# A change to a kernel

A Trainium2 kernel in Tile for eight cores. Each change is traced through the code before it is run; then its result is given, and at the end why.

## The reference

~~~python
import numpy as np
import jax
import jax.numpy as jnp
def _softmax(x, axis=-1):
    return jax.nn.softmax(x, axis=axis)
def _gelu(x):
    return jax.nn.gelu(x, approximate=True)
def _silu(x):
    return jax.nn.silu(x)
def _sigmoid(x):
    return jax.nn.sigmoid(x)
def _layernorm(x, axis=-1, eps=1e-05):
    m = jnp.mean(x, axis=axis, keepdims=True)
    v = jnp.var(x, axis=axis, keepdims=True)
    return (x - m) / jnp.sqrt(v + eps)
def _scatter_add(tgt, idx, src, axis=0):
    return tgt.at[idx].add(src)
def _segment_sum(src, seg, n):
    return jax.ops.segment_sum(src, seg, n)
kernel_name = 'mk_seq_postln_d1_jaxref_r8_803af0'
def setup_float32(seed: int=0):
    np.random.seed(seed)
    _w = jnp.asarray
    def _L0_attn_setup():
        import jax, jax.numpy as jnp
        import numpy as np
        NUM_HEADS = 16
        HIDDEN = 128
        HEAD_DIM = HIDDEN // NUM_HEADS
        def _rope_cos_sin(S, head_dim):
            inv = 1.0 / 10000.0 ** (jnp.arange(0, head_dim, 2, dtype=jnp.float32) / head_dim)
            t = jnp.arange(S, dtype=jnp.float32)
            ang = jnp.outer(t, inv)
            return (jnp.cos(ang), jnp.sin(ang))
        def _apply_rope(x, cos, sin):
            B, S, nh, hd = x.shape
            xr = x[..., 0::2]
            xi = x[..., 1::2]
            c = cos[None, :, None, :]
            s = sin[None, :, None, :]
            or_ = xr * c - xi * s
            oi_ = xr * s + xi * c
            return jnp.stack([or_, oi_], axis=-1).reshape(B, S, nh, hd)
        key = jax.random.key(0)
        k1, k2, k3, k4, k5 = jax.random.split(key, 5)
        std = 1.0 / np.sqrt(HIDDEN)
        return {'x': jax.random.normal(k1, (2, 256, HIDDEN), dtype=jnp.float32), 'wq': jax.random.normal(k2, (HIDDEN, HIDDEN), dtype=jnp.float32) * std, 'wk': jax.random.normal(k3, (HIDDEN, HIDDEN), dtype=jnp.float32) * std, 'wv': jax.random.normal(k4, (HIDDEN, HIDDEN), dtype=jnp.float32) * std, 'wo': jax.random.normal(k5, (HIDDEN, HIDDEN), dtype=jnp.float32) * std}
    _L0_attn_in = _L0_attn_setup()
    def _L0_ffn_setup():
        import jax, jax.numpy as jnp
        import numpy as np
        key = jax.random.key(0)
        kx, kw = jax.random.split(key)
        x = jax.random.normal(kx, (32, 512, 128), dtype=jnp.float32)
        weight = jax.random.normal(kw, (128, 128), dtype=jnp.float32) * 0.01
        return {'x': x, 'weight': weight}
    _L0_ffn_in = _L0_ffn_setup()
    _d = {'L0_attn_x': _L0_attn_in['x'], 'L0_attn_wq': _L0_attn_in['wq'], 'L0_attn_wk': _L0_attn_in['wk'], 'L0_attn_wv': _L0_attn_in['wv'], 'L0_attn_wo': _L0_attn_in['wo'], 'L0_ffn_weight': _L0_ffn_in['weight']}
    _x0 = _d['L0_attn_x']
    _d['L0_attn_x'] = jax.random.normal(jax.random.fold_in(jax.random.key(0), 1), (16, 512, 128), dtype=_x0.dtype)
    del _x0
    return _d
def reference_float32(L0_attn_x, L0_attn_wq, L0_attn_wk, L0_attn_wv, L0_attn_wo, L0_ffn_weight):
    def _L0_attn_ref(x, wq, wk, wv, wo):
        import jax, jax.numpy as jnp
        import numpy as np
        NUM_HEADS = 16
        HIDDEN = 128
        HEAD_DIM = HIDDEN // NUM_HEADS
        def _rope_cos_sin(S, head_dim):
            inv = 1.0 / 10000.0 ** (jnp.arange(0, head_dim, 2, dtype=jnp.float32) / head_dim)
            t = jnp.arange(S, dtype=jnp.float32)
            ang = jnp.outer(t, inv)
            return (jnp.cos(ang), jnp.sin(ang))
        def _apply_rope(x, cos, sin):
            B, S, nh, hd = x.shape
            xr = x[..., 0::2]
            xi = x[..., 1::2]
            c = cos[None, :, None, :]
            s = sin[None, :, None, :]
            or_ = xr * c - xi * s
            oi_ = xr * s + xi * c
            return jnp.stack([or_, oi_], axis=-1).reshape(B, S, nh, hd)
        B, S, H = x.shape
        nh, hd = (NUM_HEADS, HEAD_DIM)
        xq = jnp.einsum('bsh,oh->bso', x, wq).reshape(B, S, nh, hd)
        xk = jnp.einsum('bsh,oh->bso', x, wk).reshape(B, S, nh, hd)
        xv = jnp.einsum('bsh,oh->bso', x, wv).reshape(B, S, nh, hd)
        cos, sin = _rope_cos_sin(S, hd)
        xq = _apply_rope(xq.astype(jnp.float32), cos, sin).astype(x.dtype)
        xk = _apply_rope(xk.astype(jnp.float32), cos, sin).astype(x.dtype)
        scores = jnp.einsum('bqhd,bkhd->bhqk', xq, xk) / np.sqrt(hd)
        probs = jax.nn.softmax(scores.astype(jnp.float32), axis=-1).astype(xq.dtype)
        out = jnp.einsum('bhqk,bkhd->bqhd', probs, xv).reshape(B, S, nh * hd)
        return jnp.einsum('bso,ho->bsh', out, wo)
    def _L0_ffn_ref(x, weight):
        import jax, jax.numpy as jnp
        import numpy as np
        b_weight = jnp.sign(weight)
        return jnp.einsum('bsi,oi->bso', x, b_weight)
    x = L0_attn_x
    x = _layernorm(x + _L0_attn_ref(x, L0_attn_wq, L0_attn_wk, L0_attn_wv, L0_attn_wo), axis=-1)
    x = _layernorm(x + _L0_ffn_ref(x, L0_ffn_weight), axis=-1)
    return x
_drawn_inputs = setup_float32
def setup_float32(seed=0):
    import zlib
    import numpy as np
    out = dict(_drawn_inputs(seed))
    spreads = {}
    factors = {}
    for name, (base, spread) in spreads.items():
        noise = np.random.default_rng([zlib.crc32(name.encode()), seed]).standard_normal(out[name].shape)
        drawn = base * np.exp(spread * noise) if base else spread * noise
        out[name] = jnp.asarray(drawn.astype(out[name].dtype))
    for name, factor in factors.items():
        out[name] = (out[name] * factor).astype(out[name].dtype)
    return out
def setup_inputs():
    return {k: jnp.asarray(v).astype(jnp.bfloat16) for k, v in setup_float32(0).items()}
def reference(**inputs):
    out = reference_float32(**{k: v.astype(jnp.float32) for k, v in inputs.items()})
    return jax.tree.map(lambda v: v.astype(jnp.bfloat16), out)
~~~

## The kernel

This version passes the check below.

~~~python
from contextlib import ExitStack
import ml_dtypes
import numpy as np
import concourse.bass as bass
from concourse import mybir
F32 = mybir.dt.float32
BF16 = mybir.dt.bfloat16
I32 = mybir.dt.int32
ALU = mybir.AluOpType
ACTF = mybir.ActivationFunctionType
AX = mybir.AxisListType
ENG = mybir.EngineType
S = 512
H = 128
NH = 16
HD = 8
EPS = 1e-5
GRP = 3
EARLY = (2, 2, 2, 2)
SHORT = 38
WARM = (2,)
BLOCKS = [(0, 0, 256), (0, 256, 256), (1, 0, 256), (1, 256, 128), (1, 384, 96), (1, 480, 32)]
LAST = len(BLOCKS) - 1
NP = 16
LIMIT = 70.0
def input_shard_spec():
    return {"L0_attn_x": (("core_a", "core_b", "hbm"), None, None)}
def _consts():
    o = np.arange(128)
    inv = 1.0 / 10000.0 ** (np.arange(0, HD, 2, dtype=np.float32) / HD)
    ang = np.outer(inv[(o % HD) // 2], np.arange(S, dtype=np.float32))
    cos = np.cos(ang)
    sin = np.sin(ang) * np.where(o % 2 == 0, -1.0, 1.0)[:, None]
    kmask = np.zeros((128, 4), np.float32)
    hsum = np.zeros((128, NH), np.float32)
    for r in range(128):
        kmask[r, (r % 32) // 8] = 1.0
        hsum[r, r // 8] = 1.0
    bf = lambda v: np.ascontiguousarray(np.concatenate(v, axis=1).astype(ml_dtypes.bfloat16))
    return bf([cos[:, :256], sin[:, :256], kmask, hsum]), bf([cos[:, 256:], sin[:, 256:]])
def kernel(tc, ins, outs):
    nc = tc.nc
    x, wq, wk, wv, wo, wf = (ins[k] for k in ("L0_attn_x", "L0_attn_wq", "L0_attn_wk", "L0_attn_wv", "L0_attn_wo", "L0_ffn_weight"))
    out = outs[0]
    c0, c1 = _consts()
    c0_d = nc.inline_tensor(c0, "cst_0")
    c1_d = nc.inline_tensor(c1, "cst_1")
    scale = float(1.0 / np.sqrt(HD))
    with ExitStack() as es:
        cst = es.enter_context(tc.sbuf_pool(name="cst", bufs=1))
        work = es.enter_context(tc.sbuf_pool(name="work", bufs=2))
        pp = es.enter_context(tc.sbuf_pool(name="pp", bufs=NP))
        es.enter_context(tc.manual_schedule(engines={ENG.PE, ENG.Activation, ENG.DVE, ENG.SP, ENG.Pool}))
        c0_t = cst.tile([128, c0.shape[1]], BF16, name="c0_t")
        c1_t = cst.tile([128, c1.shape[1]], BF16, name="c1_t")
        w_t = {n: cst.tile([128, 128], BF16, name=f"w_{n}") for n in ("q", "k", "v", "o", "f")}
        x_t = cst.tile([128, 2, 4, H], BF16, name="x_t")
        x0 = x[0].rearrange("(p t) h -> p t h", t=4)
        nc.sync.dma_start(out=x_t[0:72, 0], in_=x0[0:72])
        nc.sync.dma_start(out=w_t["k"][:], in_=wk[:, :])
        nc.gpsimd.dma_start(out=w_t["q"][:], in_=wq[:, :])
        nc.sync.dma_start(out=c0_t[:], in_=c0_d[:, :])
        nc.sync.dma_start(out=x_t[72:128, 0], in_=x0[72:128])
        nc.sync.dma_start(out=c1_t[:], in_=c1_d[:, :])
        nc.sync.dma_start(out=x_t[:, 1], in_=x[1].rearrange("(p t) h -> p t h", t=4))
        nc.sync.dma_start(out=w_t["v"][:], in_=wv[:, :])
        nc.sync.dma_start(out=w_t["o"][:], in_=wo[:, :])
        nc.sync.dma_start(out=w_t["f"][:], in_=wf[:, :])
        tabs = [[c0_t[:, 0:256], c0_t[:, 256:512]], [c1_t[:, 0:256], c1_t[:, 256:512]]]
        kmask = c0_t[:, 512:516]
        hsum = c0_t[:, 516:532]
        ident_t = cst.tile([128, 128], BF16, name="ident_t")
        swap_t = cst.tile([128, 128], BF16, name="swap_t")
        ones_t = cst.tile([128, 128], BF16, name="ones_t")
        nhalf = cst.tile([128, 2], F32, name="nhalf")
        eps2 = cst.tile([128, 1], F32, name="eps2")
        slow = cst.tile([128, 256], mybir.dt.int16, name="slow")
        vpad = cst.tile([128, 2, 4, NH, 32], BF16, name="vpad")
        zero = cst.tile([128, 256], BF16, name="zero")
        ident, swap = ident_t[:], swap_t[:]
        one_t = cst.tile([128, 1], BF16, name="one_t")
        nc.vector.memset(one_t[:], 1.0)
        nc.vector.memset(ones_t[:], 1.0)
        nc.gpsimd.affine_select(out=ident_t[:], in_=ones_t[:], compare_op=ALU.is_equal, fill=0.0, base=0, pattern=[[-1, 128]], channel_multiplier=1)
        nc.scalar.preload_act_table_set("natural_log_exp_and_others")
        iv = ident_t[:].rearrange("p (i two) -> p i two", two=2)
        sv = swap_t[:].rearrange("p (i two) -> p i two", two=2)
        nc.vector.tensor_copy(out=sv[:, :, 0], in_=iv[:, :, 1])
        nc.vector.tensor_copy(out=sv[:, :, 1], in_=iv[:, :, 0])
        nc.gpsimd.memset(nhalf[:], -0.5)
        nc.gpsimd.memset(eps2[:], EPS * EPS)
        every = [cst.tile([min(128, qn), qn * 1024 // min(128, qn)], BF16, name=f"every{i}") for i, (_, _, qn) in enumerate(BLOCKS)]
        cc = es.enter_context(tc.collective(replica_groups=[list(range(8))], shared_outs=[e[:] for e in every], sems=len(BLOCKS)))
        vp = vpad[:].rearrange("p b k (g i) c -> p (b k) g i c", i=2)
        def ready_vpad(b):
            nc.gpsimd.memset(vpad[:, b], 0.0)
            nc.gpsimd.memset(vp[:, 4 * b:4 * b + 4, :, 0, 16:17], 1.0)
            nc.gpsimd.memset(vp[:, 4 * b:4 * b + 4, :, 1, 24:25], 1.0)
        ready_vpad(0)
        wT = cst.tile([128, 5, 128], BF16, name="wT")
        wT0 = cst.tile([128, 2, 128], BF16, name="wT0")
        nc.vector.memset(wT0[:], 0.0)
        xT = cst.tile([128, 2, S], BF16, name="xT")
        q_t = cst.tile([128, 2, S], BF16, name="q_t")
        k_t = cst.tile([128, 2, S], BF16, name="k_t")
        kz = cst.tile([128, 4, 2, S], BF16, name="kz")
        sq = cst.tile([128, 2, 2, S], BF16, name="sq")
        def mask(b, sl, a):
            nc.vector.tensor_scalar(kz[:, a, b, sl], k_t[:, b, sl], kmask[:, a:a + 1], None, ALU.mult)
        h0, h1, full = slice(0, 256), slice(256, 512), slice(0, 512)
        pools = ExitStack()
        pstb = pools.enter_context(tc.psum_pool(name="pstb", bufs=1, side="right"))
        with ExitStack() as first:
            pst = first.enter_context(tc.psum_pool(name="pst", bufs=1))
            wps = [pst.tile([128, 128], BF16, name=f"wps{i}") for i in range(2)]
            wpk = pst.tile([128, 128], BF16, name="wpk", tag="pj2")
            pj = {i: pstb.tile([128, 256], F32, name=f"pj{i}") for i in (3, 0, 1)}
            xh0 = [pstb.tile([128, 2, 64], BF16, name=f"xh{i}", tag=f"xh{i}") for i in range(2)]
            def busy(n, i=3):
                nc.tensor.matmul(pj[i][:, 0:n], lhsT=one_t[:].to_broadcast([128, 128]), rhs=one_t[:].to_broadcast([128, n]), start=True, stop=True, skip_group_check=True)
            for n in [256] * 8 + [192]:
                busy(n)
            def xT_dst(hf):
                return xT[:, 0, 256 * hf:256 * hf + 256].rearrange("h (p t) -> h t p", t=4)
            def proj(i, w):
                nc.tensor.matmul(pj[i][:], lhsT=w, rhs=xT[:, 0, h0], start=True, stop=True)
            for t in range(4):
                nc.tensor.transpose(xh0[t // 2][:, t % 2], x_t[0:64, 0, t], ident_t[0:64, 0:64])
            nc.tensor.transpose(wps[0][:], w_t["k"][:], swap)
            nc.tensor.transpose(wpk[:], w_t["k"][:], ident)
            nc.vector.tensor_copy(out=xT_dst(0)[:, 0:2], in_=xh0[0][:])
            nc.scalar.copy(out=xT_dst(0)[:, 2:4], in_=xh0[1][:])
            nc.tensor.transpose(wps[1][:], w_t["q"][:], swap)
            wpq = pstb.tile([128, 128], BF16, name="wpq", tag="xh0")
            nc.tensor.transpose(wpq[:], w_t["q"][:], ident)
            for m, src in ((1, wps[0]), (0, wpk)):
                nc.vector.tensor_copy(out=wT0[:, m].rearrange("h (j c) -> h j c", j=4)[:, :, 0:8], in_=src[:].rearrange("h (j c) -> h j c", j=4)[:, :, 0:8])
            busy(96)
            nc.vector.tensor_copy(out=wT[:, 3], in_=wps[1][:])
            nc.scalar.copy(out=wT[:, 2], in_=wpq[:])
            nc.scalar.copy(out=wT[:, 0], in_=wpk[:])
            proj(1, wT0[:, 1])
            proj(0, wT0[:, 0])
            proj(3, wT[:, 3])
            pj[2] = pst.tile([128, 256], F32, name="pj2", tag="pj2")
            proj(2, wT[:, 2])
            ev = work.tile([128, 3, 2, 256], BF16, name="ev")
            ta = work.tile([128, 3, 256], BF16, name="ta")
            tb = work.tile([128, 3, 256], BF16, name="tb")
            nc.scalar.copy(out=ev[:, 0, 0], in_=pj[0][:])
            nc.scalar.copy(out=ev[:, 1, 0], in_=pj[2][:])
            nc.scalar.copy(out=wT[:, 1], in_=wps[0][:])
            nc.vector.tensor_mul(tb[:, 0], pj[1][:], tabs[0][1])
            nc.vector.tensor_mul(tb[:, 1], pj[3][:], tabs[0][1])
            nc.vector.tensor_mul(ta[:, 0], ev[:, 0, 0], tabs[0][0])
            nc.vector.tensor_mul(ta[:, 1], ev[:, 1, 0], tabs[0][0])
            nc.vector.tensor_add(kz[:, 0, 0, h0], ta[:, 0], tb[:, 0])
            nc.vector.tensor_add(q_t[:, 0, h0], ta[:, 1], tb[:, 1])
            xh0 = [pstb.tile([128, 2, 64], BF16, name=f"xg{i}", tag=f"xh{i}") for i in range(2)]
            for t in range(4):
                nc.tensor.transpose(xh0[t // 2][:, t % 2], x_t[64:128, 0, t], ident_t[64:128, 64:128])
            nc.scalar.copy(out=xT_dst(1)[:, 0:2], in_=xh0[0][:])
            nc.scalar.copy(out=xT_dst(1)[:, 2:4], in_=xh0[1][:])
            proj(0, wT[:, 0])
            proj(1, wT[:, 1])
            nc.scalar.copy(out=ev[:, 2, 0], in_=pj[0][:])
            nc.scalar.copy(out=ev[:, 2, 1], in_=pj[1][:])
            nc.vector.tensor_mul(ta[:, 2], ev[:, 2, 0], tabs[0][0])
            nc.vector.tensor_mul(tb[:, 2], ev[:, 2, 1], tabs[0][1])
            nc.vector.tensor_add(k_t[:, 0, h0], ta[:, 2], tb[:, 2])
            mask(0, h0, 1)
        ready_vpad(1)
        nc.gpsimd.memset(zero[:], 0.0)
        nc.gpsimd.memset(slow[:], 0)
        ps0 = es.enter_context(tc.psum_pool(name="ps0", bufs=1))
        pools.close()
        ps1 = es.enter_context(tc.psum_pool(name="ps1", bufs=1))
        pacc = es.enter_context(tc.psum_pool(name="pacc", bufs=1))
        pm = es.enter_context(tc.psum_pool(name="pm", bufs=1))
        warm = list(WARM)
        def rope_half(dst, n, b, hf, bank):
            sl = (h0, h1)[hf]
            pa = bank([128, 2, 256], F32)
            for _ in range(warm.pop(0) if warm else 0):
                nc.tensor.matmul(pa[:].rearrange("p m c -> p (m c)"), lhsT=one_t[:].to_broadcast([128, 128]), rhs=one_t[:].to_broadcast([128, 512]), start=True, stop=True, skip_group_check=True)
            for m in range(2):
                nc.tensor.matmul(pa[:, m], lhsT=wT[:, n + m], rhs=xT[:, b, sl], start=True, stop=True, skip_group_check=True)
            t1 = work.tile([128, 2, 256], BF16, name="t1")
            for m in range(2):
                nc.vector.tensor_mul(t1[:, m], pa[:, m], tabs[hf][m])
            nc.vector.tensor_add(dst[:, b, sl], t1[:, 0], t1[:, 1])
        def square(eng, n, b):
            src = (q_t, k_t)[n]
            eng.tensor_tensor(out=sq[:, n, b], in0=src[:, b], in1=src[:, b], op=ALU.mult)
        def wv_t(bank):
            t = bank([128, 1024], BF16)
            nc.tensor.transpose(t[:, 0:128], w_t["v"][:], ident)
            nc.vector.tensor_copy(out=wT[:, 4], in_=t[:, 0:128])
        def x1_t(bank):
            t = bank([128, 1024], BF16)
            for i in range(4):
                nc.tensor.transpose(t[:, i * 128:(i + 1) * 128], x_t[:, 1, i], ident)
            nc.vector.tensor_copy(out=xT[:, 1].rearrange("h (p t) -> h t p", t=4), in_=t[:, 0:512].rearrange("h (t p) -> h t p", t=4))
        def vproj(b, bank):
            pv = bank([128, S], F32)
            for kt in range(4):
                nc.tensor.matmul(pv[:, kt * 128:(kt + 1) * 128], lhsT=xT[:, b, kt * 128:(kt + 1) * 128], rhs=wT[:, 4], start=True, stop=True, skip_group_check=True)
            for i in range(2):
                src = pv[:].rearrange("p (g i d) -> p g i d", i=2, d=8)[:, :, i]
                dst = vpad[:, b].rearrange("p k (g i) c -> p (k g) i c", i=2)[:, :, i, 8 * i:8 * i + 8]
                nc.vector.tensor_copy(out=dst, in_=src)
        r1 = cst.tile([128, 2, 128], BF16, name="r1")
        r2 = cst.tile([128, 2, 128], BF16, name="r2")
        mT = cst.tile([128, 128], BF16, name="mT")
        wop = cst.tile([128, 2, 4, 32], BF16, name="wop")
        mm = cst.tile([128, 128], BF16, name="mm")
        cen = cst.tile([128, 128], BF16, name="cen")
        def ffn_a():
            s1 = work.tile([128, 128], BF16, name="s1")
            s2 = work.tile([128, 128], BF16, name="s2")
            nc.gpsimd.tensor_single_scalar(s1[:], w_t["f"][:], 0.0, ALU.is_gt)
            nc.gpsimd.tensor_single_scalar(s2[:], w_t["f"][:], 0.0, ALU.is_lt)
            nc.gpsimd.tensor_tensor(out=s1[:], in0=s1[:], in1=s2[:], op=ALU.subtract)
            nc.gpsimd.memset(wop[:], 0.0)
            nc.gpsimd.tensor_copy(out=wop[:, :, :, 0:16], in_=w_t["o"][:].rearrange("h (j p c) -> h p j c", p=2, c=16))
            nc.gpsimd.tensor_tensor(out=mT[:], in0=s1[:], in1=ident, op=ALU.add)
        def ffn_b(bank):
            nc.gpsimd.tensor_scalar(cen[:], ident, -1.0 / 128.0, None, ALU.add)
            nc.gpsimd.tensor_scalar(r1[:, 1], ident, -1.0 / 128.0, float(np.sqrt(EPS)), ALU.add, ALU.mult)
            pt = bank([128, S], F32)
            nc.tensor.matmul(pt[:, 0:128], lhsT=mT[:], rhs=cen[:], start=True, stop=True)
            nc.vector.tensor_copy(out=mm[:], in_=pt[:, 0:128])
        def ffn_c(bank):
            pg = bank([128, S], F32)
            nc.tensor.matmul(pg[:, 0:128], lhsT=cen[:], rhs=mm[:], start=True, stop=True)
            nc.vector.tensor_copy(out=r1[:, 0], in_=pg[:, 0:128])
        def ffn_d(bank):
            ph = bank([128, S], F32)
            nc.tensor.matmul(ph[:, 0:256], lhsT=w_t["o"][:], rhs=r1[:].rearrange("p a c -> p (a c)"), start=True, stop=True)
            nc.vector.tensor_copy(out=r2[:].rearrange("p a c -> p (a c)"), in_=ph[:, 0:256])
        gst = {}
        def guard_a(bank):
            pn = bank([128, 2, 8, NH], F32)
            for n in range(2):
                for t in range(8):
                    nc.tensor.matmul(pn[:, n, t], lhsT=sq[:, n, t // 4, (t % 4) * 128:(t % 4 + 1) * 128], rhs=hsum, start=True, stop=True, skip_group_check=True)
            nm = work.tile([128, 2, NH], BF16, name="nm")
            nc.vector.tensor_reduce(out=nm[:], in_=pn[:].rearrange("p n t h -> p n h t"), axis=AX.X, op=ALU.max)
            gst["nm"] = nm
        def guard_b(bank):
            pt = bank([128, 2, 128], BF16)
            for n in range(2):
                nc.tensor.transpose(pt[0:NH, n], gst["nm"][:, n], ident)
            m2 = work.tile([128, 2], F32, name="m2")
            nc.vector.tensor_reduce(out=m2[0:NH], in_=pt[0:NH], axis=AX.X, op=ALU.max)
            m1 = work.tile([128, 1], F32, name="m1")
            big = work.tile([128, 1], BF16, name="big")
            nc.vector.tensor_tensor(out=m1[0:NH], in0=m2[0:NH, 0:1], in1=m2[0:NH, 1:2], op=ALU.mult)
            nc.vector.tensor_scalar(m1[0:NH], m1[0:NH], (LIMIT / scale) ** 2, None, ALU.is_le)
            nc.vector.tensor_scalar(big[0:NH], m1[0:NH], -1.0, 1.0, ALU.mult, ALU.add)
            gst["big"] = big
        flag = cst.tile([1, 1], I32, name="flag")
        def guard_c(bank):
            pf = bank([128, S], F32)
            nc.tensor.matmul(pf[0:1, 0:1], lhsT=gst["big"][0:NH], rhs=ones_t[0:NH, 0:1], start=True, stop=True)
            nc.vector.tensor_copy(out=flag[:], in_=pf[0:1, 0:1])
        def slow_softmax():
            onT_slow = cst.tile([128, 2, 2 * S], BF16, name="onT_slow")
            woT = cst.tile([128, 2, 128], BF16, name="sl_woT")
            qs = cst.tile([128, 128], BF16, name="sl_q")
            kr = cst.tile([128, S], BF16, name="sl_kr")
            km = cst.tile([128, 1], F32, name="sl_km")
            vs = cst.tile([128, 4, 4, 16], BF16, name="sl_v")
            pq = cst.tile([128, S], BF16, name="sl_p")
            pqT = cst.tile([128, 4, 128], BF16, name="sl_pT")
            mx = cst.tile([128, 1], F32, name="sl_m")
            sm = cst.tile([128, 1], F32, name="sl_s")
            o64 = cst.tile([128, 4, 16], BF16, name="sl_o64")
            on = cst.tile([128, 128], BF16, name="sl_on")
            nc.vector.memset(onT_slow[:], 0.0)
            osl = onT_slow[:].rearrange("p n s -> p (n s)")
            va = vpad[:].rearrange("p b k (j a) c -> p b k j a c", a=4)
            with tc.For_i(0, 4, 1) as a, tc.For_i(0, 8, 1) as bt:
                b = bt // 4
                nc.vector.tensor_copy(out=qs[:], in_=q_t[:].rearrange("p b s -> p (b s)")[:, bass.ds(bt * 128, 128)])
                nc.vector.tensor_copy(out=km[:], in_=kmask[:, bass.ds(a, 1)])
                nc.vector.tensor_copy(out=kr[:], in_=k_t[:].rearrange("p b s -> p (b s)")[:, bass.ds(b * 512, 512)])
                nc.vector.tensor_scalar(kr[:], kr[:], km[:], None, ALU.mult)
                nc.vector.tensor_copy(out=vs[:], in_=va[:, bass.ds(b, 1), :, :, bass.ds(a, 1), 0:16].rearrange("p n k j m c -> p (n k) (j m) c"))
                for j in range(4):
                    rows = slice(32 * j, 32 * j + 32)
                    sp = pm.tile([128, 512], F32, name="sl_sp", tag="M")
                    nc.tensor.matmul(sp[:], lhsT=qs[rows, :], rhs=kr[rows], start=True, stop=True)
                    nc.vector.tensor_reduce(out=mx[:], in_=sp[:], axis=AX.X, op=ALU.max)
                    nc.vector.tensor_scalar(mx[:], mx[:], -scale, None, ALU.mult)
                    nc.scalar.activation(pq[:], sp[:], ACTF.Exp, bias=mx[:], scale=scale, accum_out=sm[:])
                    pt = pm.tile([128, 4, 128], BF16, name="sl_pt", tag="M")
                    for kt in range(4):
                        nc.tensor.transpose(pt[:, kt], pq[:, kt * 128:(kt + 1) * 128], ident)
                    nc.vector.tensor_copy(out=pqT[:], in_=pt[:])
                    av = pm.tile([128, 16], F32, name="sl_av", tag="M")
                    for kt in range(4):
                        nc.tensor.matmul(av[:], lhsT=pqT[:, kt], rhs=vs[:, kt, j], start=kt == 0, stop=kt == 3)
                    nc.vector.reciprocal(sm[:], sm[:])
                    nc.vector.tensor_scalar(o64[:, j], av[:], sm[:], None, ALU.mult)
                nc.vector.memset(on[:], 0.0)
                nc.vector.tensor_copy(out=on[:].rearrange("p (j c) -> p j c", j=4)[:, :, 0:16], in_=o64[:])
                pt = pm.tile([128, 1024], BF16, name="sl_ot", tag="M")
                nc.tensor.transpose(pt[:, 0:128], on[:], ident)
                ot = osl[:, bass.ds((a // 2) * 1024 + bt * 128, 128)]
                nc.vector.tensor_tensor(out=ot, in0=ot, in1=pt[:, 0:128], op=ALU.add)
            for p in range(2):
                pt = pm.tile([128, 1024], BF16, name="sl_wo", tag="M")
                nc.tensor.transpose(pt[:, 0:128], wop[:, p].rearrange("h j c -> h (j c)"), ident)
                nc.vector.tensor_copy(out=woT[:, p], in_=pt[:, 0:128])
            with tc.For_i(0, 2, 1) as b:
                ph = pm.tile([128, 512], F32, name="sl_h", tag="M")
                for p in range(2):
                    nc.vector.tensor_copy(out=kr[:], in_=osl[:, bass.ds(p * 1024 + b * 512, 512)])
                    nc.tensor.matmul(ph[:], lhsT=woT[:, p], rhs=kr[:], start=p == 0, stop=p == 1)
                xb = xT[:].rearrange("p b s -> p (b s)")[:, bass.ds(b * 512, 512)]
                nc.vector.tensor_tensor(out=xb, in0=xb, in1=ph[:], op=ALU.add)
            nc.vector.memset(slow[:], -1)
            nc.vector.memset(q_t[:], 0.0)
            for b in range(2):
                for i in range(2):
                    nc.vector.memset(vpad[:, b].rearrange("p k (g i) c -> p (k g) i c", i=2)[:, :, i, 8 * i:8 * i + 8], 0.0)
        def guard():
            fv = nc.values_load(flag[0:1, 0:1], min_val=0, max_val=NH)
            with tc.If(fv > 0):
                slow_softmax()
        groups = []
        steps = {}
        def emit(grp, width):
            for c, pieces in enumerate(grp):
                col = 0
                for key, a, j, kt, qs, n in pieces:
                    steps.setdefault(key, []).append((len(groups), c, col, a, j, kt, qs - BLOCKS[key[0]][1], n))
                    col += n
            groups.append((grp, width))
        seq = []
        for blk, (b, q0, qn) in enumerate(BLOCKS[:-2]):
            nk = 512 // qn
            order = [(a, kp) for kp in range(4 // nk) for a in range(4)] if blk == 0 else [(a, kp) for a in range(4) for kp in range(4 // nk)]
            for a, kp in order:
                for j in range(4):
                    seq.append([((blk, a, kp), a, j, nk * kp + h, q0, qn) for h in range(nk)])
        A, B = LAST - 1, LAST
        (b, qa, na), (_, qb, nb) = BLOCKS[A], BLOCKS[B]
        FIRST = 12
        def bank_a(a, j):
            return [((A, a, 0), a, j, kt, qa, na) for kt in range(4)]
        def bank_b(j):
            return [((B, 0 if 4 * a + kt < FIRST else 1, 0), a, j, kt, qb, nb) for a in range(4) for kt in range(4)]
        for a in range(4):
            seq.insert(len(seq) - 16 + 4 * a + EARLY[a], bank_a(a, 3) + bank_b(3)[4 * a:4 * a + 4])
        while seq:
            n = 2 if len(groups) == SHORT else GRP
            emit(seq[:n], 512)
            seq = seq[n:]
        for a in range(4):
            emit([bank_a(a, j) for j in range(3)], 4 * na)
        emit([bank_b(j)[:FIRST] for j in range(3)], nb * FIRST)
        emit([bank_b(j)[FIRST:] for j in range(3)], nb * (16 - FIRST))
        G = len(groups)
        quads = sorted(steps)
        done_at = {key: max(t[0] for t in steps[key]) for key in quads}
        ptiles = {}
        acc = {}
        def scores(g):
            sp = (ps0, ps1)[g % 2].tile([128, GRP, 512], F32, name="sp", tag="S")
            p = pp.tile([128, GRP, 512], BF16, name="p", tag="P")
            ptiles[g] = p
            grp, width = groups[g]
            for h in range(16):
                for c, pieces in enumerate(grp):
                    if h >= len(pieces):
                        continue
                    key, a, j, kt, q0, n = pieces[h]
                    b = BLOCKS[key[0]][0]
                    col = sum(t[-1] for t in pieces[:h])
                    rows = slice(32 * j, 32 * j + 32)
                    nc.tensor.matmul(sp[:, c, col:col + n], lhsT=kz[rows, a, b, kt * 128:(kt + 1) * 128], rhs=q_t[rows, b, q0:q0 + n], start=True, stop=True, skip_group_check=True)
            n = len(grp)
            nc.scalar.activation(p[:, 0:n, 0:width], sp[:, 0:n, 0:width], ACTF.Exp, scale=scale)
        def av(key):
            blk = key[0]
            b, q0, qn = BLOCKS[blk]
            if blk not in acc:
                acc[blk] = pacc.tile([128, 2 * qn], F32, name="acc", tag="A")[:]
            for g, c, col, a, j, kt, q, n in sorted(steps[key], key=lambda t: (t[3], t[5], t[4])):
                dst = acc[blk].rearrange("p (a q) -> p a q", a=2)[32 * j:32 * j + 32, a // 2]
                pt = ptiles[g][:, c, col:col + n]
                vt = vpad[:, b, kt, 4 * j + a]
                flags = dict(start=a % 2 == 0 and kt == 0, stop=a % 2 == 1 and kt == 3, skip_group_check=True, tile_position=(0, 32 * j))
                if blk == LAST:
                    nc.tensor.matmul(dst, lhsT=pt, rhs=vt, **flags)
                else:
                    nc.tensor.matmul(dst[:, q:q + n], lhsT=vt, rhs=pt, **flags)
        class Norm:
            def __init__(self, blk, name, transposed=False):
                self.n = n = BLOCKS[blk][2] // 32
                self.acc = acc[blk].rearrange("p (a q) -> p a q", a=2)
                if transposed:
                    self.tt = self.acc.unsqueeze(2)
                else:
                    self.tt = work.tile([128, 2, n, 32], F32, name=f"tt{name}")[:]
                self.rec = work.tile([128, 2, n, 2], F32, name=f"rec{name}")
                self.pad = work.tile([128, n, 32], BF16, name=f"pad{name}")
                self.onT = work.tile([128, 32 * n], BF16, name=f"onT{name}")
            def t1(self, ps_):
                nc.vector.transpose(out=self.tt[:, ps_].rearrange("p a n c -> p (a n c)"), in_=self.acc[:, ps_].rearrange("p a q -> p (a q)"))
            def inv(self, ps_):
                nc.vector.reciprocal(self.rec[:, ps_], self.tt[:, ps_, :, 16:32:8])
            def mul(self, p):
                nc.vector.tensor_mul(
                    self.pad[:, :, 16 * p:16 * p + 16].rearrange("p n (i d) -> p n i d", i=2),
                    self.tt[:, p, :, 0:16].rearrange("p n (i d) -> p n i d", i=2),
                    self.rec[:, p].unsqueeze(3).to_broadcast([128, self.n, 2, 8]),
                )
            def t2(self):
                nc.vector.transpose(out=self.onT[:], in_=self.pad[:].rearrange("p n c -> p (n c)"))
        both = slice(0, 2)
        def send(k, res):
            b, q0, qn = BLOCKS[k]
            recv = cc.sems[k]
            ev = every[k][:]
            inc = cc.remote_dma_broadcast_einops(ev, res, remote_sem=recv, repeat="R (a t) f -> S (R a) (t f)", sizes={"t": 8})
            cc.wait_inc(recv, inc, acquire=[ev])
            ov = out.rearrange("(r b) s h -> b r s h", b=2)[b][:, q0:q0 + qn].rearrange("r (a t) h -> r a (t h)", a=ev.shape[0] // 8)
            nc.sync.dma_start(out=ov, in_=ev)
        def post_stages(blk):
            b, q0, qn = BLOCKS[blk]
            T = qn // 128
            tk = {}
            nm = Norm(blk, str(qn))
            onT = nm.onT
            nm.t1(both)
            def s_b():
                assert guard_done[0]
                nm.inv(both)
                nm.mul(0)
                nm.mul(1)
                nm.t2()
                if blk < 2:
                    nc.vector.copy_predicated(onT[:], slow[:], zero[:])
            def s_x(t):
                if t == 0:
                    tk["u"] = pm.tile([128, T, 2, 128], F32, name="u", tag="M")
                    tk["st6"] = work.tile([128, T, 6], F32, name="st6")
                    tk["mv"] = work.tile([128, T, 2], F32, name="mv")
                o2 = tk["u"][:, t].rearrange("p a c -> p (a c)")
                nc.tensor.matmul(o2, lhsT=xT[:, b, q0 + t:q0 + qn:T], rhs=r1[:].rearrange("p a c -> p (a c)"), start=True, stop=False, skip_group_check=True)
            def s_e(t):
                u, st6, mv = tk["u"], tk["st6"], tk["mv"]
                o2 = u[:, t].rearrange("p a c -> p (a c)")
                nc.tensor.matmul(o2, lhsT=onT[:, t::T], rhs=r2[:].rearrange("p a c -> p (a c)"), start=False, stop=True, skip_group_check=True)
                nc.vector.bn_stats(st6[:, t], o2)
                nc.vector.bn_aggr(mv[:, t], st6[:, t])
                if t < T - 1:
                    return
                uc = work.tile([128, T, 128], F32, name="uc")
                nc.vector.tensor_copy(out=uc[:], in_=u[:, :, 0])
                tk["uc"] = uc
                if T > 1:
                    s_v()
            def s_v():
                vv = work.tile([128, T], F32, name="vv")
                rs = work.tile([128, T], F32, name="rs")
                nc.vector.tensor_scalar(vv[:], tk["mv"][:, :, 1], 2.0, EPS * EPS, ALU.mult, ALU.add)
                nc.gpsimd.tensor_tensor(out=rs[:], in0=vv[:], in1=nhalf[:, 0:T], op=ALU.pow)
                tk["rs"] = rs
            def s_f():
                uc, rs = tk["uc"], tk["rs"]
                res = cst.tile([128, T, 128], BF16, name=f"res{blk}")
                for t in range(T):
                    nc.vector.tensor_scalar(res[:, t], uc[:, t], rs[:, t:t + 1], None, ALU.mult)
                send(blk, res[:].rearrange("p t c -> p (t c)"))
            st = [(0, (0.75 if blk < 2 else 0.45) + 0.5 * T, 0, 0, 0, s_b)]
            if T == 1:
                return [s_b, lambda: s_x(0), lambda: s_e(0), s_v, s_f]
            def s_xe(t):
                s_x(t)
                s_e(t)
            for t in range(T):
                st.append((0.43, 0.5 if t < T - 1 else 0.7 + 0.2 * T, 0, t == 0, t == T - 1, lambda t=t: s_xe(t)))
            st.append((0, 0.2 * T, 0, 0, 0, s_f))
            return st
        us = {}
        def early(k):
            b, q0, qn = BLOCKS[k]
            if k == LAST:
                us[k] = (ps0, ps1)[G % 2].tile([128, GRP, 512], F32, name="ul1", tag="S")[0:qn, 0, 0:256]
            else:
                us[k] = pm.tile([128, 256], F32, name="ul0", tag="M")[0:qn]
            nc.tensor.matmul(us[k], lhsT=xT[:, b, q0:q0 + qn], rhs=r1[:].rearrange("p a c -> p (a c)"), start=True, stop=False, skip_group_check=True)
        def proj(k, nm):
            nc.tensor.matmul(us[k], lhsT=nm.onT[:], rhs=r2[:].rearrange("p a c -> p (a c)"), start=False, stop=True, skip_group_check=True)
        def finish(k):
            u, n = us[k], BLOCKS[k][2]
            usq = work.tile([n, 256], BF16, name=f"usq{k}")
            var = work.tile([n, 1], F32, name=f"varl{k}")
            ln = work.tile([n, 1], F32, name=f"lnl{k}")
            rs = work.tile([n, 1], F32, name=f"rsl{k}")
            nc.scalar.activation(usq[:], u, ACTF.Square, scale=float(np.sqrt(1.0 / 128.0)), accum_out=var[:])
            nc.scalar.activation(ln[:], var[:], ACTF.Ln, bias=eps2[0:n])
            nc.scalar.activation(rs[:], ln[:], ACTF.Exp, scale=-0.5)
            res = cst.tile([n, 128], BF16, name=f"resl{k}")
            if k == LAST:
                nc.scalar.activation(res[:], u[:, 0:128], ACTF.Copy, scale=rs[:])
            else:
                nc.vector.tensor_scalar(res[:], u[:, 0:128], rs[:], None, ALU.mult)
            send(k, res[:])
        def pool_mask(hf):
            for a in range(4):
                sl = (h0, h1)[hf]
                nc.gpsimd.tensor_scalar(kz[:, a, 1, sl], k_t[:, 1, sl], kmask[:, a:a + 1], None, ALU.mult)
        def bank_m(shape, dt):
            return pm.tile(shape, dt, name="bm", tag="M")
        def bank_a(shape, dt):
            return pacc.tile(shape, dt, name="ba", tag="A")
        def many(f, *fs):
            def run(bank):
                f(bank)
                for g in fs:
                    g()
            return run
        def rope(*a):
            return lambda bank: rope_half(*a, bank)
        def masks(*ms):
            return lambda: [mask(*m) for m in ms]
        def sqr(eng, n, b):
            return lambda: square(eng, n, b)
        setup = [
            (0.427, 0.70, 0.40, 0, 2, many(rope(k_t, 0, 0, 1), masks((0, h0, 2)))),
            (0.427, 0.65, 0.40, 0, 4, many(x1_t, masks((0, h0, 3), (0, h1, 0)))),
            (0.11, 0.15, 0.20, 0, 5, many(wv_t, ffn_a, masks((0, h1, 1)), sqr(nc.gpsimd, 1, 0))),
            (0.427, 0.70, 0.40, 0, 7, many(rope(k_t, 0, 1, 0), masks((0, h1, 2)))),
            (0.427, 0.70, 0.40, 0, 8, many(rope(k_t, 0, 1, 1), sqr(nc.gpsimd, 1, 1), masks((0, h1, 3)))),
            (0.427, 0.70, 0.20, 0, 20, rope(q_t, 2, 1, 0)),
            (0.427, 0.70, 0.20, 0, 20, many(rope(q_t, 2, 1, 1), sqr(nc.gpsimd, 0, 1))),
            (0.427, 0.70, 0.53, 0, 9, many(rope(q_t, 2, 0, 1), sqr(nc.vector, 0, 0))),
            (0.427, 0.70, 0, 0, 20, lambda bank: vproj(0, bank)),
            (0.427, 0.70, 0, 0, 20, lambda bank: vproj(1, bank)),
            (0.43, 0.40, 0, 0, 20, guard_a),
            (0.11, 0.25, 0, 0, 20, ffn_b),
            (0.213, 0.40, 0.55, 0, 20, guard_b),
            (0.11, 0.15, 0, 0, 20, ffn_c),
            (0.03, 0.10, 0, 1, 20, many(guard_c, lambda: pool_mask(0), lambda: pool_mask(1))),
            (0.427, 0.65, 0, 0, 20, ffn_d),
        ]
        AV_ROOM = 0.3
        TWO = 10
        GC = 14
        need = {i: (t[3], t[4]) for i, t in enumerate(setup)}
        setup = [(pe, d1, d2, 1, 1, f) for pe, d1, d2, _, _, f in setup]
        todo = list(quads)
        clk = {"pe": 0.0, "dve": 0.0, "m": 0.0, "a": 0.0, "acc": 0.0}
        end = {-2: 0.0, -1: 0.0}
        chains = [[0.0, list(setup)]]
        guard_at = [None]
        guard_done = [False]
        mode = [""]
        def pe_cost(kind, base):
            return base + (0.109 if mode[0] != kind else 0.0)
        def which(chain):
            n = len(need) - len(chain[1])
            if chain is chains[0] and n < TWO and clk["a"] < clk["m"]:
                return "a"
            return "m"
        def run_stage(chain):
            setting = chain is chains[0]
            n = len(need) - len(chain[1])
            k = which(chain)
            pe, d1, d2, use, free, f = chain[1].pop(0)
            if pe:
                clk["pe"] = max(clk["pe"], chain[0], clk[k] if use else 0.0) + pe_cost("F", pe)
                mode[0] = "F"
            if setting:
                f(bank_a if k == "a" else bank_m)
            else:
                f()
            clk["dve"] = max(clk["dve"], clk["pe"] + 0.2 if pe else chain[0]) + d1
            if use:
                clk[k] = 1e9
            if free:
                clk[k] = clk["dve"] + 0.1
            clk["dve"] += d2
            if setting:
                chain[0] = 0.0
                if n == TWO - 1:
                    clk["acc"] = clk["dve"] + 0.2
                if n == GC:
                    guard_at[0] = clk["dve"] + 0.4
                elif n + 1 in need and need[n + 1][0]:
                    chain[0] = clk["dve"] + 0.2
            else:
                chain[0] = clk["dve"] + 0.2
                nxt = chain[1][0] if chain[1] else None
                if nxt and not nxt[0]:
                    chain[0] += 0.8
        nA = []
        late = []
        def after_av(key):
            blk = key[0]
            if blk == LAST - 1 and key[1] == 1:
                nA.append(Norm(blk, "A"))
                nA[0].t1(slice(0, 1))
                nA[0].inv(slice(0, 1))
                nA[0].mul(0)
            if blk == LAST - 2 and key == (blk, 3, 0):
                late.extend(post_stages(blk))
            elif blk < LAST - 2 and quads[quads.index(key) + 1][0] != blk:
                clk["dve"] = max(clk["dve"], clk["pe"] + 0.2) + 0.7
                clk["acc"] = clk["dve"] + 0.2
                chains.append([clk["dve"] + 0.25, post_stages(blk)])
        def s_cost(g):
            return {512: 0.427, 384: 0.32}.get(groups[g][1], 0.25)
        TAIL = 3
        def av_ready(g):
            if len(todo) <= TAIL or len(need) - len(chains[0][1]) < TWO:
                return False
            blk, a, kp = todo[0]
            if a == 0 and clk["acc"] > clk["pe"]:
                return False
            return done_at[todo[0]] <= g - 2 and (blk < 2 or guard_done[0])
        by_hand = {G - 4: ["post", "post", (A, 0, 0)], G - 3: [(A, 1, 0)], G - 2: ["post", (A, 3, 0)], G - 1: []}
        for g in range(G):
            while chains[0][1] and need[len(need) - len(chains[0][1])][1] <= g:
                run_stage(chains[0])
            clk["pe"] = max(clk["pe"], end[g - 2] + 0.1) + pe_cost("S", s_cost(g))
            mode[0] = "S"
            scores(g)
            end[g] = max(end[g - 1], clk["pe"] + 0.2) + 0.051 + len(groups[g][0]) * groups[g][1] / 1200.0
            limit = end[g] - 0.32 - (s_cost(g + 1) if g + 1 < G else 0.0)
            if not guard_done[0] and guard_at[0] is not None and guard_at[0] <= clk["pe"] + 0.1:
                guard()
                guard_done[0] = True
                clk["pe"] += 1.0
                end[g] += 0.3
                continue
            if g in by_hand:
                for what in by_hand[g]:
                    if what == "post":
                        late.pop(0)()
                    else:
                        while todo[0] <= what:
                            q = todo.pop(0)
                            av(q)
                            after_av(q)
                continue
            while True:
                done = False
                for chain in chains[:1] + chains[:0:-1]:
                    if not chain[1]:
                        continue
                    pe, d1, d2, use, free, f = chain[1][0]
                    if chain[0] <= clk["pe"] + 0.05 and (not use or clk[which(chain)] <= clk["pe"] + 0.05) and (pe == 0 or clk["pe"] + pe_cost("F", pe) <= limit + (0 if chain is chains[0] else 0.03)):
                        run_stage(chain)
                        done = True
                        break
                if done:
                    continue
                cost = pe_cost("A", 0.427 if not todo or todo[0][0] < A else 0.32)
                if av_ready(g) and clk["pe"] + cost <= limit - (AV_ROOM if g < 36 else 0.0):
                    q = todo.pop(0)
                    clk["pe"] += cost
                    mode[0] = "A"
                    av(q)
                    after_av(q)
                    continue
                break
        assert guard_done[0]
        nA = nA[0]
        p1 = slice(1, 2)
        nA.t1(p1)
        late.pop(0)()
        nA.inv(p1)
        nA.mul(1)
        early(A)
        for q in todo:
            av(q)
        nA.t2()
        nB = Norm(B, "B", transposed=True)
        nB.inv(both)
        nB.mul(0)
        nB.mul(1)
        late.pop(0)()
        assert len(todo) == 2 and not late and not any(chain[1] for chain in chains)
        nB.t2()
        proj(A, nA)
        early(B)
        proj(B, nB)
        finish(A)
        finish(B)
~~~

## The check

Each version is built for the chip and then run in the instruction-level simulator with its race detector on. The run must end, and the outputs must be finite and agree with the reference within bounds. A version can fail by a data race, a semaphore race, a deadlock, NaN or inf, wrong values, a read of memory that it has not written, or a refusal by the build. The simulator fills memory that was never written with NaN and refuses most reads of bytes that still belong to an earlier tile. Tile gives a tile its slot at its first write; tiles of one tag take their slots in the order in which the code first writes them, while other ready work may be reordered; a deadlock over slots is found when the kernel is built. The race detector takes semaphore waits and drains, with what follows from them, as order. Queue order serves between TensorE's matmuls and transposes, except in the row-tile case below; on another engine it does not order a compute instruction's write after an earlier compute instruction's read, whatever the distance. It also counts as data races, when nothing orders them, two engines on one PSUM bank and 32-partition quadrant, reads included; two matmuls from different row tiles of one tiling mode into one bank and quadrant; and two Pool instructions in which different Q7 cores both read or both write the same 16 partitions, the cores being counted from each operand's start partition. A wait on an engine's compute instruction covers its earlier compute instructions. Most reads of SBUF or PSUM bytes last written under another tensor's name are refused, padding included.

## Change 1, to the kernel above

~~~diff
--- before.py
+++ after.py
@@ -156,12 +156,14 @@
             nc.vector.tensor_mul(ta[:, 1], ev[:, 1, 0], tabs[0][0])
             nc.vector.tensor_add(kz[:, 0, 0, h0], ta[:, 0], tb[:, 0])
             nc.vector.tensor_add(q_t[:, 0, h0], ta[:, 1], tb[:, 1])
+            busy(160, 1)
             xh0 = [pstb.tile([128, 2, 64], BF16, name=f"xg{i}", tag=f"xh{i}") for i in range(2)]
             for t in range(4):
                 nc.tensor.transpose(xh0[t // 2][:, t % 2], x_t[64:128, 0, t], ident_t[64:128, 64:128])
             nc.scalar.copy(out=xT_dst(1)[:, 0:2], in_=xh0[0][:])
             nc.scalar.copy(out=xT_dst(1)[:, 2:4], in_=xh0[1][:])
             proj(0, wT[:, 0])
+            busy(128, 1)
             proj(1, wT[:, 1])
             nc.scalar.copy(out=ev[:, 2, 0], in_=pj[0][:])
             nc.scalar.copy(out=ev[:, 2, 1], in_=pj[1][:])
~~~

### Trace

1. The diff, in order.
 - Hunk 1a: `busy(160, 1)` after the add into `q_t[:, 0, h0]`. A matmul into `pj[1][:, 0:160]`, fp32, from `one_t` broadcast on both operands, `start=True, stop=True`.
 - Hunk 1b: `busy(128, 1)` between `proj(0, wT[:, 0])` and `proj(1, wT[:, 1])`. It writes `pj[1][:, 0:128]`. No new tile, tag, semaphore or pool.

2. Does index 1 exist when `busy` runs? `pj = {i: pstb.tile([128, 256], F32, name=f"pj{i}") for i in (3, 0, 1)}` creates 3, 0 and 1; `pj[2]` is added later and does not disturb 1. `pj[i][:, 0:n]` with n = 160 or 128 stays below 256 columns. The output has 128 partitions and 160 fp32 columns, 640 bytes, inside one 2 KiB bank. The default `i=3` shows that the helper was written to take another tile.

3. Operand legality. `one_t[:].to_broadcast([128, 128])` is a bf16 [128,1] tile with step 0 in the free dimension, as stationary; the moving operand is [128, n]. The opening calls `for n in [256] * 8 + [192]: busy(n)` use the same forms with n up to 256, so 160 and 128 are smaller versions. `one_t` is written by `nc.vector.memset(one_t[:], 1.0)` before any of them and is never written again.

4. What does `pj[1]` hold at the first insertion? `proj(1, wT0[:, 1])` wrote all 256 columns. Its reader is `nc.vector.tensor_mul(tb[:, 0], pj[1][:], tabs[0][1])`, issued in program order before the insertion. The new matmul overwrites columns 0:160, a write after a DVE read of the same tile. Tile tracks the tile's accesses and emits the wait for RAW, WAR and WAW, so PE waits on that DVE instruction's completion.

5. Does any later reader still want the old value of `pj[1]`? After the insertion `pj[1]` is read only by `nc.scalar.copy(out=ev[:, 2, 1], in_=pj[1][:])`, which follows `proj(1, wT[:, 1])`. `tb[:, 1]` comes from `pj[3]`, not `pj[1]`. So nothing consumes the junk ones-product.

6. Does `proj(1, wT[:, 1])` remove the junk wholly? It is `nc.tensor.matmul(pj[i][:], ..., start=True, stop=True)` over 256 columns: start clears the has_written bits of the bank's quadrants and overwrites every named element. The value 128.0 in columns 0:160 goes. The Trainium skill's PSUM page says a first matmul overwrites after clearing; no group is open in that bank, since every `pj` matmul starts and stops by itself.

7. Could the clear hurt another tile in the bank? PSUM tiles are padded to a bank, so `pj1`, `pj0`, `pj3`, `xh0`, `xh1` each own one. With pstb at 5 and pst at 3 (`wps0`, `wps1`, `pj2`) the eight banks are exactly full, and no tile was added. The second `busy` between `proj(0)` and `proj(1)` touches bank pj1 while ACT may read pj0: different banks.

8. Second insertion: neighbours on PE. `proj(0, wT[:, 0])` waits on ACT's `xT_dst(1)`? It reads `xT[:, 0, h0]`, columns 0:256, while `xT_dst(1)` writes 256:512, so there is no data wait. `busy(128, 1)` follows in TensorE order after `busy(160, 1)`; both write `pj[1]`, full 128-row operands, no row tiles. TensorE order covers WAW, and matmuls complete in program order.

9. Row tiles: the transposes between them use `x_t[64:128, 0, t]` with 64-row operands, writing `xh` banks. These are other banks than pj1, so the rule on different row tiles into one bank and quadrant does not meet here.

10. Deadlock question: the first `busy` now makes PE wait for `tb[:, 0]` before the xg transposes. Does that multiply depend on anything later on PE? It needs `pj[1]` and `c0_t`; DVE's earlier work needs `wps`, `wpk` and `xh0`, all issued earlier on PE. ACT's `ev` copies need `pj[0]`, `pj[2]`, issued earlier too. No cycle. The `xg` slots reuse tags `xh0`, `xh1`, whose last users are `wpq` and the old `xh0[1]`, read by ACT earlier; no order of first writes moves.

11. Group check: `skip_group_check=True` stands on `busy`, and the later `proj(1)` starts its own group after a stopped one. The scheduling model `clk` does not include this prologue, so `by_hand` and the asserts stay as they are.

12. Weighing. The riskiest access is `busy(160, 1)` over `pj[1]` just after a DVE read; Tile's tracked dependence on `tensor_mul(tb[:, 0], pj[1][:], ...)` orders it, and `proj(1, wT[:, 1])` with `start=True` over 256 columns erases the junk before ACT reads. No fault is found; a pass is expected.

Verdict before the run: it passes the check (chance of passing: 96 in 100).

### Result

The version passed the check.

## Why change 1 passed

A near version produced NaN or inf:

~~~text
concourse.bass_interp.WorkerFailure: Worker process crashed during simulation: 1 (exit code 1), 2 (exit code 1), 3 (exit code 1), 4 (exit code 1), 5 (exit code 1), 6 (exit code 1), 7 (exit code 1), 8 (exit code 1)
Worker 1 raised bass_rust.NonfiniteError: dt.float32@sp_261_set:[[1536, 128], [1, 1536]]_acted has 38125 nonfinite elements, 19.391377766927086%
(The other workers' errors are in this exception's `raised`, and on stderr.)
~~~

From that version to this one:

~~~diff
--- before.py
+++ after.py
@@ -145,5 +145,4 @@
             pj[2] = pst.tile([128, 256], F32, name="pj2", tag="pj2")
             proj(2, wT[:, 2])
-            busy(160, 1)
             ev = work.tile([128, 3, 2, 256], BF16, name="ev")
             ta = work.tile([128, 3, 256], BF16, name="ta")
@@ -158,4 +157,5 @@
             nc.vector.tensor_add(kz[:, 0, 0, h0], ta[:, 0], tb[:, 0])
             nc.vector.tensor_add(q_t[:, 0, h0], ta[:, 1], tb[:, 1])
+            busy(160, 1)
             xh0 = [pstb.tile([128, 2, 64], BF16, name=f"xg{i}", tag=f"xh{i}") for i in range(2)]
             for t in range(4):
~~~

The most fragile point is the tile chosen as scratch. `busy(160, 1)` overwrites columns 0:160 of `pj[1]` with the K=128 product of ones, 128.0, where `nc.vector.tensor_mul(tb[:, 0], pj[1][:], tabs[0][1])` has to read the swapped key projection first. The change issues the filler after that multiply, so Tile's write-after-read tracking makes TensorE wait for it. Afterwards `proj(1, wT[:, 1])`, with `start=True` over all 256 columns, replaces the junk before `nc.scalar.copy(out=ev[:, 2, 1], in_=pj[1][:])`. The `busy(128, 1)` lies before that same `proj`.

The near version issued `busy(160, 1)` right after `proj(2, wT[:, 2])`, before the multiply. Every access was still ordered, but in the wrong sense: the sine term became 128·sin for keys 0 to 159 in `kz[:, 0, 0, h0]`. Scores grew large and the `ACTF.Exp` in `scores` overflowed. The message fits: a 128 × 1536 `sp` tile has 196608 elements, and 38125 of them is 19.39%. That overflow is the mechanism is likely, since the message names only the activated tile. The deciding rules come from the code's order, Tile's dependency tracking, and the PSUM page's statement that a first matmul clears the bits and overwrites.

The trace in hindsight. Steps 4, 5 and 6 decided it: the old value is consumed before the first filler, no reader wants the junk, and the later `proj(1, wT[:, 1])` overwrites all 256 columns. The recount of step 7 holds: three `pj` tiles and two `xh` tags in `pstb`, three tags in `pst`, eight banks. The pass settles, for the simulator, the deadlock question of step 10 and the bank-sharing questions of steps 7 and 9. The chip itself is not run.

To carry over. When a filler matmul writes a live PSUM tile, check that every reader of the old value is issued before it and that a `start=True` matmul rewrites all its columns before the next read; Tile orders accesses as issued, and does not preserve a value overwritten too early.
